# A change to a kernel

A Trainium2 kernel in raw Bass. Each change is traced through the code before it is run; then its result is given, and at the end why.

## The kernel

This version passes the check below.

~~~python
from contextlib import ExitStack
import concourse.bass as bass
from concourse import mybir
F32 = mybir.dt.float32
F32R = mybir.dt.float32r
I32 = mybir.dt.int32
U32 = mybir.dt.uint32
ALU = mybir.AluOpType
ACT = mybir.ActivationFunctionType
def bass_dlrm_tower(nc, ids, dense, tables, small_ids, small_tables, w1_pairs, w1_dense, w2, params, out):
    P = 128
    B, D = dense.shape
    NT = len(tables)
    LATE = 2
    NL = len(small_tables) - LATE
    NP = NL // 2
    F = NT + NL + 1
    TILES = B // P
    LAST = TILES - 1
    SLOT = 32
    NS = P // SLOT
    NQ = P // NS
    HALF = (F - 1) // 2
    KP = w1_pairs.shape[0]
    NKP = w1_pairs.shape[1]
    H1 = w1_pairs.shape[2]
    H2 = w2.shape[2]
    J1, J2 = H1 // P, H2 // P
    GF = 4
    groups = [[list(range(a, min(a + GF, NT))) for a in range(first, NT, GF)] for first in (0, 0, LATE, LATE)]
    NG = len(groups[0])
    QC = 8
    NCH = NQ // QC
    QB = NQ // 2
    KR = 125
    LK = [small_tables[2 * p].shape[0] // KR for p in range(NP + 1)]
    LB = 2 * P
    LKMAX = max(LK)
    kinds = sorted(set(LK))
    OH = 3
    ROWS = 2
    WARM, WARM_ON = 5, 6
    NJ = 1 + NL
    NJL = NJ + LATE
    ACT_AT = [6] + [3] * (NP - 1)
    assert all(small_tables[i].shape[0] == LK[i // 2] * KR for i in range(NL + LATE))
    assert all(len(g) == NG for g in groups)
    def onehots_before(p):
        return sum(k - 1 for k in LK[:p])
    def parts_through(p):
        return 4 + 2 * p
    with ExitStack() as ctx:
        def sb(name, shape, dt=F32):
            return ctx.enter_context(nc.sbuf_tensor(name, shape, dt))
        def psum(name, shape):
            return ctx.enter_context(nc.psum_tensor(name, shape, F32))
        def sem(name):
            return ctx.enter_context(nc.semaphore(name))
        ids_sb = sb("ids_sb", [P, TILES, NT], I32)
        x_sb = sb("x_sb", [P, TILES, D])
        rows = sb("rows", [P, ROWS, NT, D])
        small_ids_sb = sb("small_ids_sb", [NL + LATE, B], I32)
        small_ids_r = sb("small_ids_r", [NL + LATE, B], F32R)
        select = sb("select", [NL + LATE, NL + LATE], F32R)
        ids_all = sb("ids_all", [P, 2, 2, B])
        featL = sb("featL", [P, TILES, NJL, P])
        table_sb = sb("table_sb", [P, 2, 2, LKMAX, D])
        table_hi = sb("table_hi", [P, 2, 2, LKMAX, D], F32R)
        table_lo = sb("table_lo", [P, 2, 2, LKMAX, D], F32R)
        onehot = sb("onehot", [P, OH, 2, B], F32R)
        onehot_act = sb("onehot_act", [P, 2, 2, B], F32R)
        row_no_i = sb("row_no_i", [P, len(kinds), LKMAX], I32)
        row_no = sb("row_no", [P, len(kinds), LKMAX])
        neg_row_no = sb("neg_row_no", [P, len(kinds), LKMAX])
        one = sb("one", [P, 1])
        ident = sb("ident", [P, P])
        featT = sb("featT", [P, 2, NQ, NS, SLOT])
        gramT = sb("gramT", [P, F + HALF, SLOT])
        pairs = sb("pairs", [P, 2, F, HALF])
        pairsT = sb("pairsT", [P, 2, NKP, P])
        w1p_sb = sb("w1p_sb", [P, NKP, H1])
        w1d_sb = sb("w1d_sb", [P, 2, H1])
        w2_sb = sb("w2_sb", [P, J1, H2])
        par_sb = sb("par_sb", [P, J1 + J2 + J2])
        h1T = sb("h1T", [P, 2, J1, P])
        h2T = sb("h2T", [P, 2, J2, P])
        y_sb = sb("y_sb", [P, TILES])
        w1x = w1d_sb[:, 0, :]
        tr_ps = psum("tr_ps", [P, 2, GF, P])
        gram_ps = psum("gram_ps", [P, 2, 2, 512])
        mlp_ps = psum("mlp_ps", [P, 2, 512])
        ids_in, small_ids_in, x_in = sem("ids_in"), sem("small_ids_in"), sem("x_in")
        w1p_in, w1d_in, w2_in, par_in = sem("w1p_in"), sem("w1d_in"), sem("w2_in"), sem("par_in")
        rows_in = [[sem(f"rows_in_{t}_{g}") for g in range(NG)] for t in range(TILES)]
        first_in = [sem(f"first_in_{n}") for n in range(4)]
        table_in = [None, None] + [sem(f"table_in_{i}") for i in range(2, NL + LATE)]
        ident_zero, ident_ready, pad_zero = sem("ident_zero"), sem("ident_ready"), sem("pad_zero")
        iota_done, row_no_ready, one_ready = sem("iota_done"), sem("row_no_ready"), sem("one_ready")
        select_ready, small_ids_cast = sem("select_ready"), sem("small_ids_cast")
        ids_spread, ids_ready, ids_ready_dve = sem("ids_spread"), sem("ids_ready"), sem("ids_ready_dve")
        hi_ready, lo_ready = sem("hi_ready"), sem("lo_ready")
        onehot_made, onehot_used = sem("onehot_made"), sem("onehot_used")
        distance_made, act_onehot_made = sem("distance_made"), sem("act_onehot_made")
        act_onehot_used = sem("act_onehot_used")
        lookup_stored, joined = sem("lookup_stored"), sem("joined")
        late_onehot_made, late_done, late_stored = sem("late_onehot_made"), sem("late_done"), sem("late_stored")
        x_turned, x_stored, w1x_ready = sem("x_turned"), sem("x_stored"), sem("w1x_ready")
        tr_done, tr_stored = sem("tr_done"), sem("tr_stored")
        gram_done, gramT_ready = sem("gram_done"), sem("gramT_ready")
        pairs_ready, pairsT_done, pairsT_ready = sem("pairs_ready"), sem("pairsT_done"), sem("pairsT_ready")
        h1_done, h1_ready = sem("h1_done"), sem("h1_ready")
        h2_done, h2_ready = sem("h2_done"), sem("h2_ready")
        y_done, y_ready, y_out = sem("y_done"), sem("y_ready"), sem("y_out")
        def h1_block(t, j):
            if t == LAST:
                return (tr_ps[:, 0, 0, :], tr_ps[:, 1, 0, :], gram_ps[:, 0, 0, 0:P], gram_ps[:, 0, 1, 0:P])[j]
            return mlp_ps[:, j // 2, (j % 2) * P:(j % 2 + 1) * P]
        def pairs_block(t, c):
            if t == LAST:
                return (mlp_ps[0:KP, 1, 0:P], gram_ps[0:KP, 1, 0, 0:P], gram_ps[0:KP, 1, 1, 0:P])[c]
            return gram_ps[0:KP, t % 2, 0, c * P:(c + 1) * P]
        def h2_block(t, j):
            if t == LAST:
                return mlp_ps[:, j, 0:P]
            return (gram_ps[:, t % 2, 0, 3 * P:4 * P], gram_ps[:, t % 2, 1, P:2 * P])[j]
        def y_block(t):
            return gram_ps[:, t % 2, 0, 0:1]
        def late_onehot(k):
            if k < 4:
                return onehot_act[0:KR, k // 2, :, k % 2 * LB:(k % 2 + 1) * LB]
            return onehot[0:KR, (k - 4) // 2, :, k % 2 * LB:(k % 2 + 1) * LB]
        def turn(t, g):
            return t * NG + g
        block = ctx.enter_context(nc.Block())
        PARTS = (slice(0, KR // 16 * 16), slice(KR // 16 * 16, KR))
        @block.sync
        def _(sp):
            def first_half(h, m):
                k = LK[0] // 2
                src = small_tables[m].rearrange("(p k) d -> p k d", p=KR)
                for part in PARTS:
                    sp.dma_start(table_sb[part, 0, m, h * k:(h + 1) * k, :],
                                 src[part, h * k:(h + 1) * k, :]).then_inc(first_in[2 * h + m], 16)
            def table(i):
                p = i // 2
                if p >= 2:
                    sp.wait_ge(lo_ready, parts_through(p - 2))
                src = small_tables[i].rearrange("(p k) d -> p k d", p=KR)
                for part in PARTS:
                    sp.dma_start(table_sb[part, p % 2, i % 2, 0:LK[p], :], src[part]).then_inc(table_in[i], 16)
            sp.dma_start(ids_sb[:, :, :], ids.rearrange("(p t) f -> p t f", t=TILES)).then_inc(ids_in, 16)
            sp.dma_start(small_ids_sb[:, :], small_ids).then_inc(small_ids_in, 16)
            for h in range(2):
                for m in range(2):
                    first_half(h, m)
            table(2)
            table(3)
            sp.dma_start(x_sb[:, :, :], dense.rearrange("(p t) d -> p t d", t=TILES)).then_inc(x_in, 16)
            for i in range(4, NL + LATE):
                table(i)
            sp.dma_start(par_sb[:, :], params).then_inc(par_in, 16)
            sp.dma_start(w1d_sb[:, :, :], w1_dense).then_inc(w1d_in, 16)
            sp.dma_start(w1p_sb[0:KP, :, :], w1_pairs).then_inc(w1p_in, 16)
            sp.dma_start(w2_sb[:, :, :], w2).then_inc(w2_in, 16)
            sp.wait_ge(y_ready, TILES)
            sp.dma_start(out.rearrange("(p t) o -> p (t o)", t=TILES), y_sb[:, :]).then_inc(y_out, 16)
            sp.wait_ge(y_out, 16)
        @block.gpsimd
        def _(pool):
            nc.gpsimd.memset(ident[:, :], 0.0).then_inc(ident_zero, 1)
            pool.wait_ge(ident_zero, 1)
            nc.gpsimd.affine_select(out=ident[:, :], in_=ident[:, :], compare_op=ALU.not_equal, fill=1.0,
                                    base=0, pattern=[[-1, P]], channel_multiplier=1).then_inc(ident_ready, 1)
            for m, n in enumerate(kinds):
                last = nc.gpsimd.iota(row_no_i[:, m, :], pattern=[[1, LKMAX]], base=0, channel_multiplier=n)
            last.then_inc(iota_done, 1)
            pool.wait_ge(ids_in, 16)
            for t in range(TILES):
                for g, fs in enumerate(groups[t]):
                    if t >= ROWS:
                        pool.wait_ge(tr_done, turn(t - ROWS, g) + 1)
                    for f in fs:
                        pool.indirect_dma_start(
                            out=rows[:, t % ROWS, f - groups[t][0][0], :], out_offset=None, in_=tables[f][:, :],
                            in_offset=bass.IndirectOffsetOnAxis(ap=ids_sb[:, t, f:f + 1].bitcast(U32), axis=0),
                        ).then_inc(rows_in[t][g], 16)
        @block.scalar
        def _(act):
            def first_high(h, m):
                k = LK[0] // 2
                act.wait_ge(first_in[2 * h + m], 32)
                nc.scalar.copy(table_hi[0:KR, 0, m, h * k:(h + 1) * k, :],
                               table_sb[0:KR, 0, m, h * k:(h + 1) * k, :]).then_inc(hi_ready, 1)
            def high_part(p, m):
                act.wait_ge(table_in[2 * p + m], 32)
                if p >= 2:
                    act.wait_ge(onehot_used, onehots_before(p - 1))
                nc.scalar.copy(table_hi[0:KR, p % 2, m, 0:LK[p], :],
                               table_sb[0:KR, p % 2, m, 0:LK[p], :]).then_inc(hi_ready, 1)
            def spread_ids(p):
                act.wait_ge(ids_spread, p + 1)
                if p >= 2:
                    act.wait_ge(onehot_used, onehots_before(p - 1))
                nc.scalar.copy(ids_all[0:KR, p % 2, :, :], mlp_ps[0:KR, :, :]).then_inc(ids_ready, 1)
            def spread_late_ids():
                act.wait_ge(ids_spread, NP + 1)
                act.wait_ge(onehot_used, onehots_before(NP - 1))
                act.wait_ge(act_onehot_made, NP - 1)
                nc.scalar.copy(ids_all[0:KR, NP % 2, :, B - LB:B],
                               mlp_ps[0:KR, 1, :].rearrange("k (m b) -> k m b", m=LATE)).then_inc(ids_ready, 1)
            def store_late():
                act.wait_ge(late_done, 1)
                nc.scalar.copy(featL[:, TILES - 2:TILES, NJ:NJL, :].rearrange("d t m p -> d m t p"),
                               mlp_ps[:, 0, :].rearrange("d (m t p) -> d m t p", m=LATE, t=2)).then_inc(late_stored, 1)
            def last_onehot(p):
                k, kind = LK[p] - 1, kinds.index(LK[p])
                act.wait_ge(ids_ready, p + 1)
                if p >= 2:
                    act.wait_ge(act_onehot_used, p - 1)
                distance = onehot_act[0:KR, p % 2, :, :]
                nc.scalar.activation(distance, ids_all[0:KR, p % 2, :, :], ACT.Abs,
                                     bias=neg_row_no[0:KR, kind, k:k + 1]).then_inc(distance_made, 1)
                act.wait_ge(distance_made, p + 1)
                nc.scalar.activation(onehot_act[0:KR, p % 2, :, :], distance.bitcast(F32), ACT.Relu, scale=-1.0,
                                     bias=one[0:KR, :]).then_inc(act_onehot_made, 1)
            def store_lookups(p):
                act.wait_ge(onehot_used, onehots_before(p + 1))
                for m in range(2):
                    nc.scalar.copy(featL[:, :, 1 + 2 * p + m, :],
                                   gram_ps[:, p % 2, m, :].rearrange("d (t p) -> d t p", t=TILES)).then_inc(lookup_stored, 1)
            def features(t, g):
                n = turn(t, g)
                fs = groups[t][g]
                act.wait_ge(tr_done, n + 1)
                if t >= 2 and g == 0:
                    act.wait_ge(gram_done, NCH * (t - 1))
                dst = featT[:, t % 2, :, :, NJ + fs[0]:NJ + fs[-1] + 1].rearrange("d q s f -> d f s q")
                src = tr_ps[:, n % 2, 0:len(fs), :].rearrange("d f (s q) -> d f s q", s=NS)
                nc.scalar.copy(dst, src).then_inc(tr_stored, 1)
            def hidden1(t, js):
                if t >= 2 and js[0] == 0:
                    act.wait_ge(h2_done, J2 * (t - 1))
                for j in js:
                    act.wait_ge(h1_done, t * J1 + (j + 1 if t == LAST else j // 2 * 2 + 2))
                    nc.scalar.activation(h1T[:, t % 2, j, :], h1_block(t, j), ACT.Relu,
                                         bias=par_sb[:, j:j + 1]).then_inc(h1_ready, 1)
            def hidden2(t):
                if t >= 2:
                    act.wait_ge(y_done, t - 1)
                for j in range(J2):
                    act.wait_ge(h2_done, t * J2 + j + 1)
                    nc.scalar.activation(h2T[:, t % 2, j, :], h2_block(t, j), ACT.Relu,
                                         bias=par_sb[:, J1 + j:J1 + j + 1]).then_inc(h2_ready, 1)
            def result(t):
                act.wait_ge(y_done, t + 1)
                nc.scalar.copy(y_sb[:, t:t + 1], y_block(t)).then_inc(y_ready, 1)
            act.wait_ge(ids_spread, 1)
            nc.scalar.copy(ids_all[0:KR, 0, 0, :], mlp_ps[0:KR, 0, :]).then_inc(ids_ready, 1)
            for h in range(2):
                for m in range(2):
                    first_high(h, m)
            act.wait_ge(ids_ready_dve, 1)
            act.wait_ge(row_no_ready, 2)
            act.wait_ge(one_ready, 1)
            last_onehot(0)
            spread_ids(1)
            for p in range(NP):
                high_part(p + 1, 0)
                high_part(p + 1, 1)
                if p + 1 == NP:
                    spread_late_ids()
                else:
                    if p >= 1:
                        spread_ids(p + 1)
                    last_onehot(p + 1)
                if p == 1:
                    act.wait_ge(x_turned, 1)
                    nc.scalar.copy(featL[:, :, 0, :], tr_ps[:, 0, :, :]).then_inc(x_stored, 1)
                if p >= 1:
                    store_lookups(p - 1)
            for g in range(NG):
                features(0, g)
            store_lookups(NP - 1)
            act.wait_ge(par_in, 16)
            for g in range(NG):
                features(1, g)
            store_late()
            hidden1(0, (0, 1, 2, 3))
            hidden2(0)
            features(2, 0)
            features(2, 1)
            result(0)
            features(2, 2)
            hidden1(1, (0, 1, 2, 3))
            features(2, 3)
            hidden2(1)
            result(1)
            features(3, 0)
            features(3, 1)
            hidden1(2, (0, 1, 2, 3))
            features(3, 2)
            hidden2(2)
            features(3, 3)
            result(2)
            hidden1(3, (0, 1, 2, 3))
            hidden2(3)
            result(3)
        @block.vector
        def _(dve):
            def first_low(h, m):
                k = LK[0] // 2
                part = (slice(0, KR), 0, m, slice(h * k, (h + 1) * k))
                dve.wait_ge(hi_ready, 2 * h + m + 1)
                nc.vector.tensor_tensor(table_lo[part], table_sb[part], table_hi[part].bitcast(F32),
                                        ALU.subtract).then_inc(lo_ready, 1)
            def low_part(p, m):
                part = (slice(0, KR), p % 2, m, slice(0, LK[p]))
                dve.wait_ge(hi_ready, parts_through(p - 1) + m + 1)
                if p >= 2:
                    dve.wait_ge(onehot_used, onehots_before(p - 1))
                nc.vector.tensor_tensor(table_lo[part], table_sb[part], table_hi[part].bitcast(F32),
                                        ALU.subtract).then_inc(lo_ready, 1)
            def onehots(p, k):
                n = onehots_before(p) + k
                if n >= OH:
                    dve.wait_ge(onehot_used, n - OH + 1)
                nc.vector.tensor_scalar(onehot[0:KR, n % OH, :, :], ids_all[0:KR, p % 2, :, :],
                                        row_no[0:KR, kinds.index(LK[p]), k:k + 1], None,
                                        ALU.is_equal).then_inc(onehot_made, 1)
            def late_onehots(ks):
                for k in ks:
                    if k == 0:
                        dve.wait_ge(ids_ready, NP + 1)
                        dve.wait_ge(act_onehot_used, NP)
                    if k == 4:
                        dve.wait_ge(onehot_used, onehots_before(NP))
                    nc.vector.tensor_scalar(late_onehot(k), ids_all[0:KR, NP % 2, :, B - LB:B],
                                            row_no[0:KR, kinds.index(LK[NP]), k:k + 1], None,
                                            ALU.is_equal).then_inc(late_onehot_made, 1)
            def arrange_pairs(t):
                dve.wait_ge(gram_done, NCH * (t + 1))
                src = gram_ps[:, t % 2, :, 0:QB * F].rearrange("p b (q g) -> p g b q", g=F)
                nc.vector.transpose(gramT[:, 0:F, :].rearrange("p g (b q) -> p g b q", b=2), src).then_inc(gramT_ready, 1)
                dve.wait_ge(gramT_ready, 2 * t + 1)
                if t >= 2:
                    dve.wait_ge(pairsT_done, NKP * (t - 1))
                flat = gramT[:, :, :].rearrange("p g f -> p (g f)")
                FC = F // NKP
                for c in range(NKP):
                    if c > 0:
                        dve.wait_ge(gramT_ready, 2 * t + 2)
                    diag = bass.AP(flat.tensor, flat.offset + SLOT + c * FC * (SLOT + 1),
                                   [list(flat.ap[0]), [SLOT + 1, FC], [SLOT, HALF]])
                    nc.vector.tensor_copy(pairs[:, t % 2, c * FC:(c + 1) * FC, :], diag).then_inc(pairs_ready, 1)
                    if c == 0:
                        nc.vector.transpose(gramT[:, F:F + HALF, :].rearrange("p g (b q) -> p g b q", b=2),
                                            src[:, 0:HALF]).then_inc(gramT_ready, 1)
            def pairs_turned(t):
                if t >= 2:
                    dve.wait_ge(h1_done, J1 * (t - 1))
                for c in range(NKP):
                    dve.wait_ge(pairsT_done, NKP * t + (c + 1 if t == LAST else NKP))
                    nc.vector.tensor_copy(pairsT[0:KP, t % 2, c, :], pairs_block(t, c)).then_inc(pairsT_ready, 1)
            def join(t, fs, tables_stored):
                dve.wait_ge(x_stored, 1)
                dve.wait_ge(lookup_stored, tables_stored)
                if t >= 2:
                    dve.wait_ge(late_stored, 1)
                    dve.wait_ge(gram_done, NCH * (t - 1))
                dst = featT[:, t % 2, :, :, fs].rearrange("d q s f -> d f s q")
                nc.vector.tensor_copy(dst, featL[:, t, fs, :].rearrange("d f (s q) -> d f s q", s=NS)).then_inc(joined, 1)
            nc.vector.memset(one[:, :], 1.0).then_inc(one_ready, 1)
            nc.vector.memset(featT[:, :, :, :, F:SLOT], 0.0).then_inc(pad_zero, 1)
            dve.wait_ge(ident_ready, 1)
            nc.vector.tensor_copy(select[:, :], ident[0:NL + LATE, 0:NL + LATE]).then_inc(select_ready, 1)
            dve.wait_ge(iota_done, 1)
            nc.vector.tensor_copy(row_no[:, :, :], row_no_i[:, :, :]).then_inc(row_no_ready, 1)
            nc.vector.tensor_scalar(neg_row_no[:, :, :], row_no_i[:, :, :], -1.0, None,
                                    ALU.mult).then_inc(row_no_ready, 1)
            dve.wait_ge(small_ids_in, 16)
            nc.vector.tensor_copy(small_ids_r[:, :], small_ids_sb[:, :]).then_inc(small_ids_cast, 1)
            dve.wait_ge(ids_spread, 1)
            nc.vector.tensor_copy(ids_all[0:KR, 0, 1, :], mlp_ps[0:KR, 1, :]).then_inc(ids_ready_dve, 1)
            dve.wait_ge(ids_ready_dve, 1)
            dve.wait_ge(ids_ready, 1)
            dve.wait_ge(row_no_ready, 2)
            onehots(0, 0)
            first_low(0, 0)
            first_low(0, 1)
            onehots(0, 1)
            onehots(0, 2)
            first_low(1, 0)
            first_low(1, 1)
            for k in range(3, LK[0] - 1):
                onehots(0, k)
            for p in range(1, NP):
                if p == 1:
                    low_part(1, 0)
                dve.wait_ge(ids_ready, p + 1)
                for k in range(LK[p] - 1):
                    if p == 1 and k == 2:
                        low_part(1, 1)
                    if k in (4, 6):
                        low_part(p + 1, (k - 4) // 2)
                    onehots(p, k)
            dve.wait_ge(w1d_in, 16)
            nc.vector.tensor_tensor(w1x, w1d_sb[:, 0, :], w1d_sb[:, 1, :], ALU.add).then_inc(w1x_ready, 1)
            join(0, slice(0, NJ - 2), NL - 2)
            late_onehots(range(0, 3))
            join(0, slice(NJ - 2, NJ), NL)
            late_onehots(range(3, 6))
            join(1, slice(0, NJ), NL)
            late_onehots(range(6, LK[NP]))
            arrange_pairs(0)
            pairs_turned(0)
            join(2, slice(0, NJL), NL)
            arrange_pairs(1)
            pairs_turned(1)
            join(3, slice(0, NJL), NL)
            arrange_pairs(2)
            pairs_turned(2)
            arrange_pairs(3)
            pairs_turned(3)
        @block.tensor
        def _(pe):
            def spread(p):
                if p >= 1:
                    pe.wait_ge(ids_ready, p)
                if p == 1:
                    pe.wait_ge(ids_ready_dve, 1)
                for m in range(2):
                    one_table = select[:, 2 * p + m:2 * p + m + 1]
                    every_row = bass.AP(one_table.tensor, one_table.offset, [list(one_table.ap[0]), [0, KR]])
                    last = nc.tensor.matmul(mlp_ps[0:KR, m, :], every_row, small_ids_r[:, :], start=True, stop=True)
                last.then_inc(ids_spread, 1)
            def spread_late():
                pe.wait_ge(ids_ready, NP)
                for m in range(LATE):
                    one_table = select[:, NL + m:NL + m + 1]
                    every_row = bass.AP(one_table.tensor, one_table.offset, [list(one_table.ap[0]), [0, KR]])
                    last = nc.tensor.matmul(mlp_ps[0:KR, 1, m * LB:(m + 1) * LB], every_row,
                                            small_ids_r[:, B - LB:B], start=True, stop=True)
                last.then_inc(ids_spread, 1)
            def late_lookups(ks):
                for k in ks:
                    pe.wait_ge(late_onehot_made, k + 1)
                    if k == 0:
                        pe.wait_ge(ids_ready, NP + 1)
                    for m in range(LATE):
                        if k == 0:
                            pe.wait_ge(hi_ready, parts_through(NP - 1) + m + 1)
                            pe.wait_ge(lo_ready, parts_through(NP - 1) + m + 1)
                        for part in (table_hi, table_lo):
                            last = nc.tensor.matmul(mlp_ps[:, 0, m * LB:(m + 1) * LB], part[0:KR, NP % 2, m, k, :],
                                                    late_onehot(k)[:, m, :],
                                                    start=(k == 0 and m == 0 and part is table_hi),
                                                    stop=(k == LK[NP] - 1 and m == LATE - 1 and part is table_lo))
                if k == LK[NP] - 1:
                    last.then_inc(late_done, 1)
            def product(p, m, part, k, rows_of_k, start=False, stop=False):
                return nc.tensor.matmul(gram_ps[:, p % 2, m, :], part[0:KR, p % 2, m, k, :], rows_of_k[0:KR, m, :],
                                        start=start, stop=stop)
            def lookups(p, k, first, stop):
                if k < LK[p] - 1:
                    n = onehots_before(p) + k
                    pe.wait_ge(onehot_made, n + 1)
                    rows_of_k = onehot[:, n % OH, :, :]
                else:
                    pe.wait_ge(act_onehot_made, p + 1)
                    rows_of_k = onehot_act[:, p % 2, :, :]
                if p == 0:
                    h = k // (LK[0] // 2)
                    for m in range(2):
                        pe.wait_ge(hi_ready, 2 * h + m + 1)
                        product(p, m, table_hi, k, rows_of_k, start=first)
                    for m in range(2):
                        pe.wait_ge(lo_ready, 2 * h + m + 1)
                        last = product(p, m, table_lo, k, rows_of_k, stop=stop)
                else:
                    for m in range(2):
                        if first:
                            pe.wait_ge(hi_ready, parts_through(p - 1) + m + 1)
                            pe.wait_ge(lo_ready, parts_through(p - 1) + m + 1)
                        product(p, m, table_hi, k, rows_of_k, start=first)
                        last = product(p, m, table_lo, k, rows_of_k, stop=stop)
                if k == LK[p] - 1:
                    last.then_inc(act_onehot_used, 1)
                else:
                    last.then_inc(onehot_used, 1)
            def keep_busy(n, place):
                for i in range(n):
                    nc.tensor.matmul(place, ident[:, :], ident[:, :], start=True, stop=True)
            def turn_features(t, g):
                n = turn(t, g)
                pe.wait_ge(rows_in[t][g], 16 * len(groups[t][g]))
                if n >= 2:
                    pe.wait_ge(tr_stored, n - 1)
                for i, f in enumerate(groups[t][g]):
                    last = nc.tensor.transpose(tr_ps[:, n % 2, i, :], rows[:, t % ROWS, f - groups[t][0][0], :], ident[:, :])
                last.then_inc(tr_done, 1)
            def gram(t, cs=range(NCH)):
                if cs[0] == 0:
                    pe.wait_ge(joined, t + 2)
                    pe.wait_ge(tr_stored, turn(t, NG - 1) + 1)
                    if t >= 2:
                        pe.wait_ge(pairsT_ready, NKP * (t - 1))
                        pe.wait_ge(y_ready, t - 1)
                for c in cs:
                    for q in range(c * QC, (c + 1) * QC):
                        for s in range(NS):
                            own = featT[:, t % 2, q, s, :]
                            last = nc.tensor.matmul(gram_ps[SLOT * s:SLOT * (s + 1), t % 2, q // QB,
                                                            (q % QB) * F:(q % QB + 1) * F],
                                                    own, own[:, 0:F], start=True, stop=True)
                    last.then_inc(gram_done, 1)
            def turn_pairs(t, cs=range(NKP)):
                if t < LAST:
                    pe.wait_ge(gramT_ready, 2 * (t + 1))
                flat = pairs[:, t % 2, :, :].rearrange("p f k -> p (f k)")
                for c in cs:
                    pe.wait_ge(pairs_ready, NKP * t + c + 1)
                    if t == LAST and c == 1:
                        pe.wait_ge(gramT_ready, 2 * (t + 1))
                    nc.tensor.transpose(pairs_block(t, c), flat[:, c * KP:(c + 1) * KP],
                                        ident[:, :]).then_inc(pairsT_done, 1)
            def layer1_dense(t, j):
                nc.tensor.matmul(h1_block(t, j), w1x[:, j * P:(j + 1) * P], featL[:, t, 0, :],
                                 start=(j % 2 == 0 or t == LAST), stop=False)
            def layer1_pairs(t, j, c):
                last = nc.tensor.matmul(h1_block(t, j), w1p_sb[0:KP, c, j * P:(j + 1) * P],
                                        pairsT[0:KP, t % 2, c, :], start=False,
                                        stop=(c == NKP - 1 and (j % 2 == 1 or t == LAST)))
                if c == NKP - 1:
                    last.then_inc(h1_done, 1)
            def layer1_start(t):
                if t == 0:
                    pe.wait_ge(late_stored, 1)
                for j in range(J1):
                    if t >= 1:
                        pe.wait_ge(h1_ready, (t - 1) * J1 + j // 2 * 2 + 2)
                    layer1_dense(t, j)
            def layer1(t):
                pe.wait_ge(pairsT_ready, NKP * (t + 1))
                for j in range(J1):
                    for c in range(NKP):
                        layer1_pairs(t, j, c)
            def layer1_last(t, cs):
                for c in cs:
                    pe.wait_ge(pairsT_ready, NKP * t + c + 1)
                    for j in range(J1):
                        layer1_pairs(t, j, c)
            def layer2_product(t, j, c):
                last = nc.tensor.matmul(h2_block(t, j), w2_sb[:, c, j * P:(j + 1) * P],
                                        h1T[:, t % 2, c, :], start=(c == 0), stop=(c == J1 - 1))
                if c == J1 - 1:
                    last.then_inc(h2_done, 1)
            def layer2(t):
                for j in range(J2):
                    pe.wait_ge(h1_ready, t * J1 + J1 - 1 + j)
                    for c in range(J1):
                        if j == 0 and c == J1 - 1:
                            pe.wait_ge(h1_ready, (t + 1) * J1)
                        layer2_product(t, j, c)
            def layer2_last(t):
                for c in range(J1):
                    pe.wait_ge(h1_ready, t * J1 + c + 1)
                    for j in range(J2):
                        layer2_product(t, j, c)
            def layer3(t):
                for c in range(J2):
                    pe.wait_ge(h2_ready, t * J2 + c + 1)
                    last = nc.tensor.matmul(y_block(t), h2T[:, t % 2, c, :],
                                            par_sb[:, J1 + J2 + c:J1 + J2 + c + 1], start=(c == 0), stop=(c == J2 - 1))
                last.then_inc(y_done, 1)
            pe.wait_ge(one_ready, 1)
            ones = bass.AP(one[:, :].tensor, one[:, :].offset, [list(one[:, :].ap[0]), [0, P]])
            for i in range(WARM):
                nc.tensor.matmul(gram_ps[:, 1, 1, 0:P], ones, ones, start=True, stop=True)
            pe.wait_ge(ident_ready, 1)
            pe.wait_ge(select_ready, 1)
            pe.wait_ge(small_ids_cast, 1)
            spread(0)
            keep_busy(WARM_ON, gram_ps[:, 1, 1, 0:P])
            for p in range(NP):
                if p >= 2:
                    pe.wait_ge(lookup_stored, 2 * (p - 1))
                chunks = list(range(LK[p] - 1))
                chunks.insert(ACT_AT[p], LK[p] - 1)
                for i, k in enumerate(chunks):
                    if i == 1:
                        if p + 1 < NP:
                            spread(p + 1)
                        else:
                            spread_late()
                    if p == 1 and i == 2:
                        pe.wait_ge(x_in, 16)
                        for t in range(TILES):
                            last = nc.tensor.transpose(tr_ps[:, 0, t, :], x_sb[:, t, :], ident[:, :])
                        last.then_inc(x_turned, 1)
                    if p == NP - 1 and i >= 2 and i % 2 == 0 and i // 2 <= NG:
                        if i == 2:
                            pe.wait_ge(x_stored, 1)
                        turn_features(0, i // 2 - 1)
                    lookups(p, k, first=(i == 0), stop=(i == LK[p] - 1))
            turn_features(1, 0)
            turn_features(1, 1)
            pe.wait_ge(pad_zero, 1)
            late_lookups(range(0, 2))
            pe.wait_ge(lookup_stored, NL)
            gram(0, (0, 1))
            late_lookups(range(2, 5))
            turn_features(1, 2)
            turn_features(1, 3)
            gram(0, (2, 3))
            late_lookups(range(5, LK[NP]))
            gram(1, (0, 1))
            turn_pairs(0)
            pe.wait_ge(w1x_ready, 1)
            layer1_start(0)
            pe.wait_ge(w1p_in, 16)
            pe.wait_ge(par_in, 16)
            layer1(0)
            gram(1, (2, 3))
            pe.wait_ge(w2_in, 16)
            layer2(0)
            turn_features(2, 0)
            layer1_start(1)
            turn_pairs(1)
            turn_features(2, 1)
            layer3(0)
            turn_features(2, 2)
            layer1(1)
            turn_features(2, 3)
            layer2(1)
            gram(2, (0, 1))
            layer3(1)
            gram(2, (2, 3))
            layer1_start(2)
            turn_features(3, 0)
            keep_busy(3, gram_ps[:, 1, 1, 0:P])
            turn_pairs(2)
            turn_features(3, 1)
            layer1(2)
            turn_features(3, 2)
            layer2(2)
            turn_features(3, 3)
            layer3(2)
            pe.wait_ge(tr_stored, TILES * NG - 1)
            layer1_dense(LAST, 0)
            gram(3, (0, 1))
            layer1_dense(LAST, 1)
            pe.wait_ge(y_ready, LAST)
            layer1_dense(LAST, 2)
            gram(3, (2, 3))
            layer1_dense(LAST, 3)
            keep_busy(5, mlp_ps[:, 0, 0:P])
            turn_pairs(LAST, (0, 1))
            layer1_last(LAST, (0,))
            turn_pairs(LAST, (2,))
            layer1_last(LAST, (1, 2))
            layer2_last(LAST)
            layer3(LAST)
def kernel(**inputs):
    import numpy as np
    import concourse.bacc as bacc
    from concourse.bass_utils import run_bass_kernel_spmd
    P = 128
    NT = 26
    SMALL = (8, 4)
    LATE = 2
    F = NT + 1
    HALF = (F - 1) // 2
    D = inputs["r_dense_features"].shape[1]
    w1 = np.asarray(inputs["W_top1"])
    H1 = w1.shape[1]
    H2 = inputs["W_top2"].shape[1]
    size = [inputs[f"tbl_{f}"].shape[0] for f in range(NT)]
    small = [f for n, count in zip(sorted(set(size)), SMALL) for f in [f for f in range(NT) if size[f] == n][:count]]
    large = [f for f in range(NT) if f not in small]
    NL = len(small)
    gathered = small[NL - LATE:] + large
    slots = [0] + [1 + f for f in small + large]
    place = np.zeros((F, F), np.int64)
    iu, ju = np.triu_indices(F, k=1)
    place[iu, ju] = place[ju, iu] = D + np.arange(len(iu))
    order = np.array([place[slots[f], slots[(f + k) % F]] for f in range(F) for k in range(1, HALF + 1)])
    KP = F * HALF // 3
    w1_pairs = w1[order].reshape(3, KP, H1).transpose(1, 0, 2)
    w1_dense = np.stack([w1[0:D], w1[D + len(iu):]], axis=1)
    w2 = np.asarray(inputs["W_top2"]).reshape(-1, P, H2).transpose(1, 0, 2)
    params = np.concatenate([np.asarray(inputs[k]).reshape(-1, P).T for k in ("b_top1", "b_top2", "W_top3")], axis=1)
    ids = np.asarray(inputs["ids"])
    B = ids.shape[0]
    small_ids = ids[:, small].reshape(P, B // P, NL).transpose(2, 1, 0).reshape(NL, B)
    data = {"ids": ids[:, gathered], "small_ids": small_ids, "dense": inputs["r_dense_features"], "w1_pairs": w1_pairs,
            "w1_dense": w1_dense, "w2": w2, "params": params}
    data.update({f"tbl_{i}": inputs[f"tbl_{i}"] for i in range(NT)})
    nc = bacc.Bacc("TRN2", target_bir_lowering=False, num_devices=1)
    arrays, aps = {}, {}
    for name, a in data.items():
        a = np.ascontiguousarray(a)
        arrays[f"in_{name}"] = a
        aps[name] = nc.dram_tensor(f"in_{name}", a.shape, mybir.dt.from_np(a.dtype), kind="ExternalInput").ap()
    out = nc.dram_tensor("out_y", (B, 1), F32, kind="ExternalOutput").ap()
    bass_dlrm_tower(nc, aps["ids"], aps["dense"], [aps[f"tbl_{i}"] for i in gathered],
                    aps["small_ids"], [aps[f"tbl_{i}"] for i in small], aps["w1_pairs"], aps["w1_dense"], aps["w2"], aps["params"], out)
    r = run_bass_kernel_spmd(nc, [arrays], core_ids=[0])
    return r.results[0]["out_y"]
~~~

## The check

Each version is built for the chip and then run in the instruction-level simulator with its race detector on. The run must end, and the outputs must be finite and agree with the reference within bounds. A version can fail by a data race, a semaphore race, a deadlock, NaN or inf, wrong values, a read of memory that it has not written, or a refusal by the build. The simulator fills memory that was never written with NaN and refuses most reads of bytes that still belong to an earlier tile.

## Change 1, to the kernel above

~~~diff
--- before.py
+++ after.py
@@ -112,16 +112,14 @@
         h2_done, h2_ready = sem("h2_done"), sem("h2_ready")
         y_done, y_ready, y_out = sem("y_done"), sem("y_ready"), sem("y_out")
         def h1_block(t, j):
-            if t == LAST:
-                return (tr_ps[:, 0, 0, :], tr_ps[:, 1, 0, :], gram_ps[:, 0, 0, 0:P], gram_ps[:, 0, 1, 0:P])[j]
             return mlp_ps[:, j // 2, (j % 2) * P:(j % 2 + 1) * P]
         def pairs_block(t, c):
             if t == LAST:
-                return (mlp_ps[0:KP, 1, 0:P], gram_ps[0:KP, 1, 0, 0:P], gram_ps[0:KP, 1, 1, 0:P])[c]
+                return (tr_ps[0:KP, 0, 0, :], tr_ps[0:KP, 1, 0, :], gram_ps[0:KP, 1, 0, 0:P])[c]
             return gram_ps[0:KP, t % 2, 0, c * P:(c + 1) * P]
         def h2_block(t, j):
             if t == LAST:
-                return mlp_ps[:, j, 0:P]
+                return tr_ps[:, j, 1, :]
             return (gram_ps[:, t % 2, 0, 3 * P:4 * P], gram_ps[:, t % 2, 1, P:2 * P])[j]
         def y_block(t):
             return gram_ps[:, t % 2, 0, 0:1]
@@ -241,7 +239,7 @@
                 if t >= 2 and js[0] == 0:
                     act.wait_ge(h2_done, J2 * (t - 1))
                 for j in js:
-                    act.wait_ge(h1_done, t * J1 + (j + 1 if t == LAST else j // 2 * 2 + 2))
+                    act.wait_ge(h1_done, t * J1 + j // 2 * 2 + 2)
                     nc.scalar.activation(h1T[:, t % 2, j, :], h1_block(t, j), ACT.Relu,
                                          bias=par_sb[:, j:j + 1]).then_inc(h1_ready, 1)
             def hidden2(t):
@@ -265,6 +263,8 @@
             last_onehot(0)
             spread_ids(1)
             for p in range(NP):
+                if p >= 1:
+                    store_lookups(p - 1)
                 high_part(p + 1, 0)
                 high_part(p + 1, 1)
                 if p + 1 == NP:
@@ -276,8 +276,6 @@
                 if p == 1:
                     act.wait_ge(x_turned, 1)
                     nc.scalar.copy(featL[:, :, 0, :], tr_ps[:, 0, :, :]).then_inc(x_stored, 1)
-                if p >= 1:
-                    store_lookups(p - 1)
             for g in range(NG):
                 features(0, g)
             store_lookups(NP - 1)
@@ -288,19 +286,19 @@
             hidden1(0, (0, 1, 2, 3))
             hidden2(0)
             features(2, 0)
+            result(0)
             features(2, 1)
-            result(0)
             features(2, 2)
+            features(2, 3)
             hidden1(1, (0, 1, 2, 3))
-            features(2, 3)
             hidden2(1)
+            features(3, 0)
             result(1)
-            features(3, 0)
             features(3, 1)
             hidden1(2, (0, 1, 2, 3))
             features(3, 2)
+            features(3, 3)
             hidden2(2)
-            features(3, 3)
             result(2)
             hidden1(3, (0, 1, 2, 3))
             hidden2(3)
@@ -519,17 +517,17 @@
                 flat = pairs[:, t % 2, :, :].rearrange("p f k -> p (f k)")
                 for c in cs:
                     pe.wait_ge(pairs_ready, NKP * t + c + 1)
-                    if t == LAST and c == 1:
+                    if t == LAST and c == 2:
                         pe.wait_ge(gramT_ready, 2 * (t + 1))
                     nc.tensor.transpose(pairs_block(t, c), flat[:, c * KP:(c + 1) * KP],
                                         ident[:, :]).then_inc(pairsT_done, 1)
             def layer1_dense(t, j):
                 nc.tensor.matmul(h1_block(t, j), w1x[:, j * P:(j + 1) * P], featL[:, t, 0, :],
-                                 start=(j % 2 == 0 or t == LAST), stop=False)
+                                 start=(j % 2 == 0), stop=False)
             def layer1_pairs(t, j, c):
                 last = nc.tensor.matmul(h1_block(t, j), w1p_sb[0:KP, c, j * P:(j + 1) * P],
                                         pairsT[0:KP, t % 2, c, :], start=False,
-                                        stop=(c == NKP - 1 and (j % 2 == 1 or t == LAST)))
+                                        stop=(c == NKP - 1 and j % 2 == 1))
                 if c == NKP - 1:
                     last.then_inc(h1_done, 1)
             def layer1_start(t):
@@ -613,8 +611,8 @@
             turn_features(1, 3)
             gram(0, (2, 3))
             late_lookups(range(5, LK[NP]))
+            turn_pairs(0)
             gram(1, (0, 1))
-            turn_pairs(0)
             pe.wait_ge(w1x_ready, 1)
             layer1_start(0)
             pe.wait_ge(w1p_in, 16)
@@ -626,34 +624,29 @@
             turn_features(2, 0)
             layer1_start(1)
             turn_pairs(1)
+            layer3(0)
             turn_features(2, 1)
-            layer3(0)
             turn_features(2, 2)
+            turn_features(2, 3)
+            gram(2, (0, 1))
             layer1(1)
-            turn_features(2, 3)
+            gram(2, (2, 3))
             layer2(1)
-            gram(2, (0, 1))
-            layer3(1)
-            gram(2, (2, 3))
             layer1_start(2)
             turn_features(3, 0)
-            keep_busy(3, gram_ps[:, 1, 1, 0:P])
             turn_pairs(2)
+            layer3(1)
             turn_features(3, 1)
             layer1(2)
             turn_features(3, 2)
+            keep_busy(3, tr_ps[:, 1, 3, :])
+            turn_features(3, 3)
+            layer1_start(LAST)
+            gram(3, (0, 1))
             layer2(2)
-            turn_features(3, 3)
+            gram(3, (2, 3))
             layer3(2)
-            pe.wait_ge(tr_stored, TILES * NG - 1)
-            layer1_dense(LAST, 0)
-            gram(3, (0, 1))
-            layer1_dense(LAST, 1)
-            pe.wait_ge(y_ready, LAST)
-            layer1_dense(LAST, 2)
-            gram(3, (2, 3))
-            layer1_dense(LAST, 3)
-            keep_busy(5, mlp_ps[:, 0, 0:P])
+            keep_busy(3, gram_ps[:, 0, 1, P:2 * P])
             turn_pairs(LAST, (0, 1))
             layer1_last(LAST, (0,))
             turn_pairs(LAST, (2,))
~~~

### Trace

**Step 1. Hunks in order.**
- `h1_block`: the LAST tile moves to `mlp_ps` banks 0 and 1, two blocks per bank.
- `pairs_block` LAST: `tr_ps` bank 0, `tr_ps` bank 1, `gram_ps` (1,0). `h2_block` LAST: `tr_ps[:, j, 1, :]`.
- `hidden1`: every tile waits for `h1_done` in pairs of j.
- ACT: `store_lookups(p - 1)` moves to the top of the p trip.
- ACT tail: `result(0)`, `features(2,3)`, `features(3,0)` and `features(3,3)` change places.
- `turn_pairs`: the second `gramT_ready` wait for LAST moves to c == 2.
- `layer1_dense`/`layer1_pairs`: the LAST exceptions to start and stop go.
- PE: `turn_pairs(0)` goes before `gram(1,(0,1))`. The tail is reordered, with `keep_busy(3, tr_ps[:, 1, 3, :])`, `layer1_start(LAST)` and `keep_busy(3, gram_ps[:, 0, 1, P:2 * P])`. The `tr_stored` 15 and `y_ready` 3 waits go.

**Step 2. Numbers.** NT = 16, NL = 10, NP = 5, F = 27, TILES = 4, LAST = 3, NG = 4, NCH = 4, J1 = 4, J2 = 2, NKP = 3. `tr_ps` is two banks of four 128-column slots. Tiles 2 and 3 have groups [2–5], [6–9], [10–13], [14,15].

**Step 3. Does the `store_lookups` move deadlock?** Trip p = 1 waits `onehots_before(1)`, all DVE one-hots of pair 0. PE needs for them `act_onehot_made` 1 and `ids_ready` 1, both earlier on ACT. Trip p = 2 waits for pair 1's one-hots. DVE runs `low_part(2)` inside pair 1, needing `high_part(2, m)`, issued in trip 1. Pair 1's last one-hot came in trip 0. Trip 4 waits for pair 3; `high_part(4)` is in trip 3 and `last_onehot(3)` in trip 2. PE's own `lookup_stored, 2 * (p - 1)` at pair 3 is 4, met in trip 2. No cycle. Each pair's last chunk is a DVE one-hot, so the store still follows the whole sum.

**Step 4. Early `turn_pairs(0)`.** It waits `gramT_ready` 2, which needs `gram_done` 4 from `gram(0,(2,3))`, already issued. DVE reaches `arrange_pairs(0)` after `late_onehots(range(6, ...))`, which PE's late lookups have already consumed. It writes bank (0,0) after both transposes have read it. `gram(1)` then writes (1,0) and (1,1), clear of DVE's read of (0,0).

**Step 5. Can PE and ACT lock in tile 2?** `gram(2,(0,1))` now precedes `layer1(1)` and waits `joined` 4, `tr_stored` 12, `pairsT_ready` 3, `y_ready` 1. ACT runs `features(2,0)`, `result(0)`, `features(2,1..3)` before `hidden1(1)`, so 12 is reachable without `layer1(1)`. `result(0)` needs `layer3(0)`, issued before `turn_features(2,1)`. `join(2)` needs `gram_done` 4. No lock.

**Step 6. Tile 3 waits.** `layer3(1)` waits `h2_ready` 4 from `hidden2(1)`, which ACT runs ahead of `features(3,0)`. `result(1)` then finds `y_done` 2. `gram(3)` waits `tr_stored` 16; ACT's `features(3,3)` sits after `hidden1(2)` and `features(3,2)`, needing only `layer1(2)` and transposes already issued. `hidden2(2)` comes later, and so does `layer2(2)`. No cycle.

**Step 7. `keep_busy(3, tr_ps[:, 1, 3, :])`.** PE order is `turn_features(3,1)`, `layer1(2)`, `turn_features(3,2)`, this block, `turn_features(3,3)`. Who last used bank 1 of `tr_ps`? `turn_features(3,1)` has n = 13, so n % 2 = 1. It writes four slots, 0 to 3, and increments `tr_done` to 14. ACT's `features(3,1)` waits `tr_done` 14 and copies `tr_ps[:, n % 2, 0:len(fs), :]` with len 4, slot 3 included. It then raises `tr_stored` to 14.

Does PE wait for `tr_stored` 14 before the filler? `turn_features(3,2)` has n = 14 and runs `pe.wait_ge(tr_stored, n - 1)`, which is 13; that covers n = 0 to 12 only. `turn_features(3,3)` asks for 14, but it comes after the filler. `keep_busy` has no wait of its own.

**Step 8. Is there an indirect order?** `layer1(2)` waits `pairsT_ready` 9, from DVE's `pairs_turned(2)`. That depends on `h1_done` 4 and `pairsT_done` 9; before it, `arrange_pairs(2)` depends on `gram_done` 12 and `pairsT_done` 3. None needs ACT past `features(3,1)`. `rows_in[3][2]` comes from Pool behind `tr_done` 7. The `h1_ready` values waited for in `layer1_start(2)` stop at 8, from `hidden1(1)`, earlier on ACT. The next ACT facts PE waits for are `tr_stored` 14 and `h1_ready` 10, both after the filler.

So PE's writes of columns 384:512 of that bank are unordered against ACT's read of the same columns. Elapsed time in `layer1(2)` is no order. The Trainium skill's PSUM page also says a TensorE write and a ScalarE read in one bank and quadrant at once raise a collision.

**Step 9. Remaining places.**
- `layer1_start(LAST)` waits `h1_ready` 10 for bank 0 and 12 for bank 1, so `hidden1(2)` has left each. j = 0 starts and clears the bank's bits, then j = 1 overwrites its clear columns: the PSUM page's one-`first_mm` idiom with disjoint columns.
- `hidden1(3)` waits 14 for j = 0 and 1, when PE writes only bank 1. That holds.
- The second `keep_busy` writes `h2_block(2,1)`'s place, after `layer3(2)` waited `h2_ready` 6.
- `turn_pairs(LAST,(0,1))` writes `tr_ps` after `gram(3)` waited `tr_stored` 16. c = 2 writes (1,0) after `gramT_ready` 8.
- `layer2_last` rewrites `tr_ps` banks after `pairsT_ready` 12, and j = 0, 1 lie in separate banks.
- `gram(3)` into (1,·) is covered by `y_ready` 2 and `pairsT_ready` 6.

**Step 10. Weighing.** One fault stands: the filler in `tr_ps` bank 1, slot 3, against `features(3,1)`. No deadlock or build refusal appears ahead of it. Wrong values could follow only if ACT ran late; the missing order exists on every schedule. The forecast is a data race report between the PE filler and the ACT copy.

Verdict before the run: it fails with a data race (chance of passing: 5 in 100).

### Result

The version failed with a data race.

~~~text
PsumBankConflict: PSUM bank conflict (core 0): PE WRITE(tr_ps) and the earlier Activation READ(tr_ps) both use PSUM bank 1, partitions 0-31, and nothing orders them: the earlier instruction is Activation instruction #70 and engine PE is only synchronized with Activation instructions through #68.
Prior Instruction I-454 : ACT TensorCopy wait:S[tr_done]>=14 out=[dt.float32@featT_set+4113:[[8192, 128], [1, 4], [32, 4], [128, 32]]] in=[dt.float32@tr_ps_set+512:[[1024, 128], [1, 512]]]  update:S[tr_stored]++1
Current Instruction I-1668 :  PE Matmult out=[dt.float32@tr_ps_set+896:[[1024, 128], [1, 128]]] in=[dt.float32@ident_set:[[128, 128], [1, 128]], dt.float32@ident_set:[[128, 128], [1, 128]]] start_tensor_calc=True stop_tensor_calc=True tile_size=(128, 128) tile_position=(0, 0) 
~~~

## Trying a fix

Step 7 found this: PE I-1668 writes `tr_ps_set+896`, slot 3 of bank 1, from `keep_busy(3, tr_ps[:, 1, 3, :])`; ACT I-454, waiting `tr_done` 14, is `features(3, 1)`, which reads that bank. The filler needs a bank whose readers PE has already awaited.

~~~diff
--- before.py
+++ after.py
@@ -640,5 +640,5 @@
             layer1(2)
             turn_features(3, 2)
-            keep_busy(3, tr_ps[:, 1, 3, :])
+            keep_busy(3, gram_ps[:, 1, 1, 0:P])
             turn_features(3, 3)
             layer1_start(LAST)
~~~

In `gram_ps` bank (1,1) the last readers are `arrange_pairs(1)`, awaited through `gramT_ready` 4, and `hidden2(1)`, awaited through `h2_ready` 4 in `layer3(1)`. `result(1)` reads (1,0), another bank, and `gram(3)` later overwrites its own columns with start set. The patch adds no wait, so no new deadlock. The remaining risk is a fault elsewhere in the reordered tail that this report hid; a recount of its bank reuse finds none. Chance of passing: 90 in 100.

The patched version passed the check.

The run confirms that the patched version passes the check as a whole, but it was not run on a chip. The patch cures the fault: the filler leaves the bank that ACT may still be reading, and PE gains no wait. It gives up only the filler's place in `tr_ps`. Another mend was `pe.wait_ge(tr_stored, 14)` before the filler, which would hold the filler until `features(3, 1)` is done.

## Why change 1 failed

The rule is from the PSUM page and the message: a TensorE write and a ScalarE read of one bank × quadrant must be ordered, whichever columns they touch.

Before the change the three fillers stood behind `turn_features(3, 0)` and wrote `gram_ps` bank (1,1). PE had by then passed `turn_pairs(1)` and `layer3(1)`, whose waits cover that bank's readers.

A chip run that overlapped the two would raise `PSUM_COLLISION` and could read wrong data, and a late copy would take identity rows as features.

The trace in hindsight. The forecast was right. Steps 7 and 8 decided it, and both hold: the semaphore value before the filler against the one needed, then the search for an indirect order. Step 3 ("Each pair's last chunk is a DVE one-hot", `low_part(2)` inside pair 1) rested on the values of `LK`, which come from table sizes not printed. The failing run reached the filler with ACT's `features(3, 1)` already executed, so none of the locks weighed in steps 3 to 5 stopped it before that point. It stopped at the conflict and left open the `gram(3)` waits of step 6, the places of step 9 and the output values. The patched version keeps all of these and passed, so in the simulator no second fault was hidden behind the first. No run tested any hunk alone.

To carry over. When a filler matmul is put into a double-buffered PSUM bank, check that every earlier access of that bank by another engine, in the quadrants that the filler writes, is ordered before it, by PE's own wait or through a chain of waits. A wait of `n - 1` before turn n frees only turn n's own bank, and the other bank is freed by the next turn's wait.
